# A change to a kernel

A Trainium2 kernel in raw Bass. Each change is traced through the code before it is run; then its result is given, and at the end why.

## The inputs

From the reference program:

~~~python
kernel_name = 'mk_xattn_seq_d4_seqx_r8_2e4dce'
~~~

The reference program's inputs, by name, type and shape:

~~~text
x: float32 [4, 256, 256]
ctx_2048: float32 [4, 256, 256]
mask_BxS2_bf1: bool [4, 256]
L0_xattn_ln1_w: float32 [256]
L0_xattn_ln1_b: float32 [256]
L0_xattn_ln2_w: float32 [256]
L0_xattn_ln2_b: float32 [256]
L0_xattn_maa_x: float32 [256]
L0_xattn_maa_w1: float32 [256, 160]
L0_xattn_maa_w2: float32 [5, 32, 256]
L0_xattn_maa_stack: float32 [5, 256]
L0_xattn_time_decay: float32 [256]
L0_xattn_decay_w1: float32 [256, 64]
L0_xattn_decay_w2: float32 [64, 256]
L0_xattn_faaaa: float32 [32, 8]
L0_xattn_Wr: float32 [256, 256]
L0_xattn_Wk: float32 [256, 256]
L0_xattn_Wv: float32 [256, 256]
L0_xattn_Wg: float32 [256, 256]
L0_xattn_Wo: float32 [256, 256]
L0_xattn_gn_w: float32 [256]
L0_xattn_gn_b: float32 [256]
L0_xattn_ffn_maa_k: float32 [256]
L0_xattn_ffn_maa_r: float32 [256]
L0_xattn_ffn_Wk: float32 [256, 256]
L0_xattn_ffn_Wr: float32 [256, 256]
L0_xattn_ffn_Wv: float32 [256, 256]
L1_xattn_Wq: float32 [256, 256]
L1_xattn_Wk: float32 [256, 256]
L1_xattn_Wv: float32 [256, 256]
L1_xattn_Wo: float32 [256, 256]
L1_xattn_ln_gamma: float32 [256]
L1_xattn_ln_beta: float32 [256]
L1_xattn_gate: float32 [1]
L2_xattn_ln1_w: float32 [256]
L2_xattn_ln1_b: float32 [256]
L2_xattn_ln2_w: float32 [256]
L2_xattn_ln2_b: float32 [256]
L2_xattn_maa_x: float32 [256]
L2_xattn_maa_w1: float32 [256, 160]
L2_xattn_maa_w2: float32 [5, 32, 256]
L2_xattn_maa_stack: float32 [5, 256]
L2_xattn_time_decay: float32 [256]
L2_xattn_decay_w1: float32 [256, 64]
L2_xattn_decay_w2: float32 [64, 256]
L2_xattn_faaaa: float32 [32, 8]
L2_xattn_Wr: float32 [256, 256]
L2_xattn_Wk: float32 [256, 256]
L2_xattn_Wv: float32 [256, 256]
L2_xattn_Wg: float32 [256, 256]
L2_xattn_Wo: float32 [256, 256]
L2_xattn_gn_w: float32 [256]
L2_xattn_gn_b: float32 [256]
L2_xattn_ffn_maa_k: float32 [256]
L2_xattn_ffn_maa_r: float32 [256]
L2_xattn_ffn_Wk: float32 [256, 256]
L2_xattn_ffn_Wr: float32 [256, 256]
L2_xattn_ffn_Wv: float32 [256, 256]
L3_xattn_ln1_scale: float32 [256]
L3_xattn_ln1_offset: float32 [256]
L3_xattn_wq1: float32 [256, 2048]
L3_xattn_bq1: float32 [2048]
L3_xattn_wk1: float32 [256, 2048]
L3_xattn_bk1: float32 [2048]
L3_xattn_wv1: float32 [256, 2048]
L3_xattn_bv1: float32 [2048]
L3_xattn_wo1: float32 [2048, 256]
L3_xattn_bo1: float32 [256]
L3_xattn_bias_k1: float32 [1, 1, 16, 128]
L3_xattn_bias_v1: float32 [1, 1, 16, 128]
L3_xattn_ln2_scale: float32 [256]
L3_xattn_ln2_offset: float32 [256]
L3_xattn_wq2: float32 [256, 2048]
L3_xattn_bq2: float32 [2048]
L3_xattn_wk2: float32 [256, 2048]
L3_xattn_bk2: float32 [2048]
L3_xattn_wv2: float32 [256, 2048]
L3_xattn_bv2: float32 [2048]
L3_xattn_wo2: float32 [2048, 256]
L3_xattn_bo2: float32 [256]
L3_xattn_bias_k2: float32 [1, 1, 16, 128]
L3_xattn_bias_v2: float32 [1, 1, 16, 128]
L3_xattn_ln_mlp_scale: float32 [256]
L3_xattn_ln_mlp_offset: float32 [256]
L3_xattn_w_fc1: float32 [256, 1024]
L3_xattn_b_fc1: float32 [1024]
L3_xattn_w_fc2: float32 [1024, 256]
L3_xattn_b_fc2: float32 [256]
~~~

## The kernel

This version passes the check below. Parts that the changes do not touch are left out, as marked.

~~~python
from contextlib import ExitStack
import concourse.bass as bass
from concourse import mybir
F32 = mybir.dt.float32
F32R = mybir.dt.float32r
U8 = mybir.dt.uint8
ALU = mybir.AluOpType
ACT = mybir.ActivationFunctionType
AX_X = mybir.AxisListType.X
P = 128
B, T, E = 4, 256, 256
NTOK = B * T
C = E // P
TILES = NTOK // P
HALF = 512
S = 8
EPS = 1e-5
H1, D1 = 16, 16
HPC = P // D1
# ... lines 20 to 30 left out
BQ, BK, BIASK = (BFC1 + FT + 32 * i for i in range(3))
HMASK = BIASK + 32
NVA = HMASK + HPC
# ... lines 34 to 36 left out
def build_program(nc, x_in, ctx_in, mask_in, prev_in, s0_in, const_in, wrk_in, vec_in, veca_in,
                  w1l_in, w3_in, wv_in, rows_in, bv_in, biasv_in, fc1_in, fc2_in, out):
    with ExitStack() as stack:
        def sem(name):
            return stack.enter_context(nc.semaphore(name))
        def sb(name, shape, dt=F32, where=stack):
            return where.enter_context(nc.sbuf_tensor(name, shape, dt))
# ... lines 44 to 48 left out
        CONST = sb("CONST", [P, 3, P])
        IDENT, CENTER, MEAN8 = CONST[:, 0, :], CONST[:, 1, :], CONST[:, 2, :]
        EPSC = sb("EPSC", [P, 1])
        VEC = sb("VEC", [P, 2, NV])
        VECA = sb("VECA", [P, NVA])
        PREV = sb("PREV", [P, 2, TILES])
        S0 = sb("S0", [P, S * S])
        CTh = sb("CTh", [P, C, NTOK], F32R)
        CTl = sb("CTl", [P, C, NTOK], F32R)
        KV1 = sb("KV1", [P, 2, 2048])
        K1 = KV1[:, 0, :].rearrange("p (c t) -> p c t", c=C)
        V1 = KV1[:, 1, :].rearrange("p (m d) -> p m d", m=TILES)
        W1L = sb("W1L", [P, 4, C, E])
        BFC2 = sb("BFC2", [P, E])
        CF = sb("CF", [P, T])
        with ExitStack() as scope:
            AR = sb("AR", [P, 14 * 2048 + 2056], F32, scope)
            WRK = sb("WRK", [P, NW], F32, scope)
        with ExitStack() as scope:
            Q1h = sb("Q1h", [P, C, NTOK], F32R, scope)
# ... lines 69 to 88 stand in the diff
            Hl = sb("Hl", [P, C, NTOK], F32R, scope)
            WQK = sb("WQK", [P, 2, E], F32, scope)
            WQKh = sb("WQKh", [P, 2, 2, E], F32R, scope)
            WQKl = sb("WQKl", [P, 2, 2, E], F32R, scope)
            WO3 = sb("WO3", [P, E], F32, scope)
            WOh = sb("WOh", [P, 2, E], F32R, scope)
            WOl = sb("WOl", [P, 2, E], F32R, scope)
# ... lines 96 to 98 left out
            Q3h = sb("Q3h", [P, 2, NTOK], F32R, scope)
            Q3l = sb("Q3l", [P, 2, NTOK], F32R, scope)
# ... lines 101 to 103 left out
            V3h = sb("V3h", [P, TILES, 2 * D3], F32R, scope)
            V3l = sb("V3l", [P, TILES, 2 * D3], F32R, scope)
# ... lines 106 to 148 left out
        banks = [stack.enter_context(nc.psum_tensor(f"bank{i}", [P, 512], F32)) for i in range(8)]
        ld_x, ld_c, ld_small, ld_wrk, ld_w1l, ld_mask = (sem(n) for n in (
            "ld_x", "ld_c", "ld_small", "ld_wrk", "ld_w1l", "ld_mask"))
        eps_set, gate_done = sem("eps_set"), sem("gate_done")
        ln_stats, ln_mv, ln_var, ln_root, ln_inv, ln_rows = (sem(n) for n in (
            "ln_stats", "ln_mv", "ln_var", "ln_root", "ln_inv", "ln_rows"))
        turned = sem("turned")
        x_sum = sem("x_sum")
        ct_hi, ct_lo, at_ready, k1_proj, k1_hi, k1_lo, v1_proj, v1_ready, mask_f, mask_r, mask_b = (
            sem(n) for n in ("ct_hi", "ct_lo", "at_ready", "k1_proj", "k1_hi", "k1_lo", "v1_proj",
                             "v1_ready", "mask_f", "mask_r", "mask_b"))
        xn_ready, sx_ready, xmix_ready, m1_ready, m1_tanh, mix_ready, mix_scaled, x5_ready = (
            sem(n) for n in ("xn_ready", "sx_ready", "xmix_ready", "m1_ready", "m1_tanh", "mix_ready",
                             "mix_scaled", "x5_ready"))
        proj_ready, proj_out, decay_e, gate_th, g_ready = (
            sem(n) for n in ("proj_ready", "proj_out", "decay_e", "gate_th", "g_ready"))
        moved = {n: sem(f"moved_{n}") for n in "wkvra"}
        coef_rk, coef_ready, bonus_ready, state0, outer_dve, outer_pool, scanned, read_out, summed = (
            sem(n) for n in ("coef_rk", "coef_ready", "bonus_ready", "state0", "outer_dve", "outer_pool",
                             "scanned", "read_out", "summed"))
        att_out, centered, squared, gvar, groot, ginv, gnorm, gaff, y_ready, wo_ready = (
            sem(n) for n in ("att_out", "centered", "squared", "gvar", "groot", "ginv", "gnorm", "gaff",
                             "y_ready", "wo_ready"))
# ... lines 172 to 182 stand in the diff
            sem(n) for n in ("ld_wo", "ld_aux", "ld_bo", "ld_fc1", "ld_fc2", "ld_bfc2"))
        hb_ready = sem("hb_ready")
        h_rows, h_hi, h_lo, wqk_hi, wqk_lo, wo_hi, wo_lo, wv_hi, wv_lo, key_hi, key_lo = (
            sem(n) for n in ("h_rows", "h_hi", "h_lo", "wqk_hi", "wqk_lo", "wo_hi", "wo_lo", "wv_hi", "wv_lo",
                             "key_hi", "key_lo"))
        qk_full, qk_hi, qk_lo, v_full, v_added, v_hi, v_lo, o_full, o_added = (
            sem(n) for n in ("qk_full", "qk_hi", "qk_lo", "v_full", "v_added", "v_hi", "v_lo", "o_full",
                             "o_added"))
        s3_ready, s3_max, s3_shift, p3_ready, p3_inv, p3_scaled, p3_bias, p3_turned, pt3_hi, pt3_lo = (
            sem(n) for n in ("s3_ready", "s3_max", "s3_shift", "p3_ready", "p3_inv", "p3_scaled", "p3_bias",
                             "p3_turned", "pt3_hi", "pt3_lo"))
        c3_ready, c3_hi, c3_lo = sem("c3_ready"), sem("c3_hi"), sem("c3_lo")
        pb_clear, pb_one, aux_ready, waux_out, pb_turned, pbt_out, aux_rows = (
            sem(n) for n in ("pb_clear", "pb_one", "aux_ready", "waux_out", "pb_turned", "pbt_out", "aux_rows"))
        hm_ready, fc1_ready, gelu_out, fc2_ready = (
            sem(n) for n in ("hm_ready", "fc1_ready", "gelu_out", "fc2_ready"))
        stored = sem("stored")
# ... lines 200 to 202 left out
        def ln_dve(dve, n, src):
            for m in range(TILES):
                nc.vector.bn_stats(STAT[:, m, :], src[:, m, :]).then_inc(ln_stats, 1)
            for m in range(TILES):
                dve.wait_ge(ln_stats, TILES * n + m + 1)
                nc.vector.bn_aggr(MV[:, m, :], STAT[:, m, :]).then_inc(ln_mv, 1)
            dve.wait_ge(ln_mv, TILES * (n + 1))
            nc.vector.tensor_scalar(VE[:, 0, :], MV[:, :, 1], EPS, None, ALU.add).then_inc(ln_var, 1)
            dve.wait_ge(ln_root, n + 1)
            nc.vector.reciprocal(VE[:, 2, :], VE[:, 1, :]).then_inc(ln_inv, 1)
            dve.wait_ge(ln_inv, n + 1)
            for m in range(TILES):
                nc.vector.tensor_scalar(XNT[:, m, :], src[:, m, :], MV[:, m, 0:1], VE[:, 2, m:m + 1],
                                        ALU.subtract, ALU.mult).then_inc(ln_rows, 1)
# ... lines 217 to 219 left out
        def turn(pe, src, c, hf):
            for k in range(4):
                last = nc.tensor.transpose(banks[2 * c + hf][:, k * P:(k + 1) * P],
                                           src[:, 4 * hf + k, c * P:(c + 1) * P], IDENT)
            last.then_inc(turned, 1)
        def ln_turn(pe, n):
            for hf in range(2):
                pe.wait_ge(ln_rows, TILES * n + 4 * hf + 4)
                for c in range(C):
                    turn(pe, XNT, c, hf)
# ... lines 230 to 241 stand in the diff
        PROLOGUE = [("qk", 0), ("qk", 1), ("v", 0), ("qk", 2), ("qk", 3)]
        def slots(case):
            return [[x for x in PROJ[s] if case != "last" or s < 4]
                    + ([("o", s - 3)] if case != "first" or s >= 3 else []) for s in range(8)]
        def flat(case):
            return [x for y in slots(case) for x in y]
        def earlier(line):
            step = {"qk": 8, "v": 4, "o": 8}
            return [(k, n - step[k]) for k, n in line]
        def products(case, s):
# ... lines 252 to 254 left out
            elif case == "end":
                at, before = len(PROLOGUE + flat("first") + flat("last")), flat("last")[-4:]
                line = todo = [("o", 5), ("o", 6), ("o", 7)]
            else:
                at = len(PROLOGUE) + (0 if case == "first" else len(flat("first")))
                before = PROLOGUE[-4:] if case == "first" else earlier(flat("steady")[-4:])
# ... lines 261 to 264 left out
        def wait_taken(eng, I, product):
            if product is not None:
                kind, n = product
                if kind == "qk":
                    eng.wait_ge(qk_lo, 8 * I + n + 1)
                elif kind == "v":
                    eng.wait_ge(v_added, 4 * I + n + 1)
                else:
                    eng.wait_ge(o_added, 8 * I + n + 1)
# ... lines 274 to 281 left out
        def _(sp):
# ... lines 283 to 286 left out
            sp.dma_start(W1L[:, :, :, :], w1l_in).then_inc(ld_w1l, 16)
# ... lines 288 to 308 left out
            sp.wait_ge(x_sum, 8)
# ... lines 310 to 377 left out
        def _(pe):
# ... lines 379 to 384 left out
            def rows(bank, w, rhs, pair):
                for k in range(2):
                    m = 2 * pair + k
                    for c in range(C):
                        last = nc.tensor.matmul(banks[bank][:, k * E:(k + 1) * E],
                                                rhs[:, 4 * c + m // 2, (m % 2) * P:(m % 2) * P + P],
                                                w[:, c * E:(c + 1) * E], start=(c == 0), stop=(c == C - 1))
                return last
# ... lines 393 to 407 left out
            def rwkv(li, n_ln, xs):
# ... lines 409 to 439 left out
                for q in range(4):
                    c, hf = q // 2, q % 2
                    nc.tensor.matmul(banks[4 + q][:, :], WRK[:, DW2 + P * c:DW2 + P * c + P],
                                     DT[:, hf * HALF:(hf + 1) * HALF], start=True, stop=True).then_inc(proj_ready, 1)
# ... lines 444 to 473 left out
                for pair in range(4):
                    pe.wait_ge(y_ready, 4 * (li + 1))
                    rows(pair, WRK[:, WO:WO + 512], YT, pair).then_inc(wo_ready, 1)
                pe.wait_ge(x_sum, xs + 4)
# ... lines 478 to 480 left out
                    proj(4 + q, WRK, FK, XK, q % 2, q // 2).then_inc(fk_ready, 1)
                pe.wait_ge(xkr_ready, 4 * li + 4)
                for pair in range(4):
                    rows(pair, WRK[:, FR:FR + 512], XR, pair).then_inc(fr_ready, 1)
                pe.wait_ge(fk_sq, 4 * (li + 1))
                for pair in range(4):
# ... lines 487 to 494 stand in the diff
                    qs = slice((2 * b + tt) * P, (2 * b + tt) * P + P)
                    ks = slice(b * T, (b + 1) * T)
                    for n, (q, k) in enumerate(((Q1h, KMh), (Q1h, KMl), (Q1l, KMh))):
                        last = nc.tensor.matmul(banks[g_par(j)][:, tt * T:(tt + 1) * T], q[:, c, qs],
                                                k[:, (j // 4) % 2, ks], start=(n == 0), stop=(n == 2))
# ... lines 500 to 524 stand in the diff
                for c, hf in TURN_ORDER:
                    turn(pe, X, c, hf)
                pe.wait_ge(xt_ready, 4)
                for q in range(4):
                    proj(4 + q, W1L[:, 0, :, :].rearrange("p c e -> p (c e)"), 0,
# ... lines 530 to 554 stand in the diff
            audio()
            rwkv(1, 3, 12)
            def three(out_, lh, ll, rh, rl, first, last):
                nc.tensor.matmul(out_, lh, rh, start=first, stop=False)
                nc.tensor.matmul(out_, lh, rl, start=False, stop=False)
                return nc.tensor.matmul(out_, ll, rh, start=False, stop=last)
            def product(I, kind, n, bank, before):
                wait_taken(pe, I, before)
                if kind == "qk":
# ... lines 564 to 566 left out
                    for c in range(C):
                        cs, ts = slice(c * D3, (c + 1) * D3), slice(hf * HALF, (hf + 1) * HALF)
# ... lines 569 to 588 left out
            def scores3(I, s):
                par, b, G = s // 4, s % 4, 8 * I + s
                pe.wait_ge(qk_lo, 8 * I + 4 * par + 2 * (b // 2) + 2)
                pe.wait_ge(key_lo, 2 * I + par + 1)
                for tt in range(2):
                    if not (isinstance(G, int) and G < 1):
                        pe.wait_ge(p3_ready, 2 * G - 1 + tt)
                    ts = slice((2 * b + tt) * P, (2 * b + tt + 1) * P)
                    three(banks[tt][:, 0:KEYS], Q3h[:, par, ts], Q3l[:, par, ts], K3h[:, par, b, :],
                          K3l[:, par, b, :], True, True).then_inc(s3_ready, 1)
            def turn3(I, s):
                G = 8 * I + s
# ... lines 601 to 698 left out
        def _(act):
            def context():
# ... lines 701 to 705 left out
                for i, (c, hf) in enumerate(TURN_ORDER):
                    act.wait_ge(turned, 4 + i + 1)
                    nc.scalar.activation(AT[:, 4 * c + 2 * hf:4 * c + 2 * hf + 2, :],
                                         banks[2 * c + hf][:, :].rearrange("p (b t) -> p b t", b=2), ACT.Identity,
                                         scale=VECA[:, G1 + c:G1 + c + 1],
# ... lines 711 to 718 left out
            def shifted_rows(li, n_ln, n_turn, w, b, prev):
                ln_act(act, n_ln)
                nc.scalar.copy(XN[:, :, 0], PREV[:, prev, :]).then_inc(xn_ready, 1)
                for i, (c, hf) in enumerate(TURN_ORDER):
                    act.wait_ge(turned, 4 * n_turn + i + 1)
                    nc.scalar.activation(XN[:, 4 * c + 2 * hf:4 * c + 2 * hf + 2, 1:T + 1],
                                         banks[2 * c + hf][:, :].rearrange("p (b t) -> p b t", b=2), ACT.Identity,
                                         scale=lnw(li, w, c), bias=lnw(li, b, c)).then_inc(xn_ready, 1)
# ... lines 727 to 730 left out
            def rwkv(li, n_ln, n_turn):
# ... lines 732 to 740 left out
                for q in range(4):
                    act.wait_ge(proj_ready, 22 * li + 2 + q + 1)
                    take(q, WT, ACT.Exp, bias=lnw(li, TD, q // 2)).then_inc(proj_out, 1)
                for q in range(4):
                    act.wait_ge(proj_out, 18 * li + 2 + q + 1)
                    v = WT[:, 4 * (q // 2) + 2 * (q % 2):4 * (q // 2) + 2 * (q % 2) + 2, :]
                    nc.scalar.activation(v, v, ACT.Exp, scale=-1.0).then_inc(decay_e, 1)
# ... lines 748 to 751 left out
                for q in range(4):
                    act.wait_ge(proj_ready, 22 * li + 18 + q + 1)
                    take(q, TH, ACT.Tanh, scale=0.5).then_inc(gate_th, 1)
                for k in range(S):
# ... lines 756 to 760 left out
                    nc.scalar.copy(SS[k % 2][:, :, 0], S0[:, S * k:S * k + S]).then_inc(state0, 1)
# ... lines 762 to 776 left out
                for q in range(4):
                    act.wait_ge(fk_pos, 4 * li + q + 1)
                    c, hf = q // 2, q % 2
                    sl = slice(4 * c + 2 * hf, 4 * c + 2 * hf + 2)
                    nc.scalar.activation(KK2[:, sl, :], KK[:, sl, :], ACT.Square).then_inc(fk_sq, 1)
                for pair in range(4):
                    act.wait_ge(fr_ready, 4 * li + pair + 1)
                    nc.scalar.activation(RR[:, 2 * pair:2 * pair + 2, :],
                                         banks[pair][:, :].rearrange("p (b t) -> p b t", b=2), ACT.Tanh,
                                         scale=0.5).then_inc(fr_th, 1)
            def audio():
                for i, (c, hf) in enumerate(TURN_ORDER):
                    act.wait_ge(turned, 16 + i + 1)
                    nc.scalar.copy(XT1[:, c, hf * HALF:(hf + 1) * HALF], banks[2 * c + hf][:, :]).then_inc(xt_ready, 1)
                nc.scalar.activation(GT[:, :], VECA[:, GATE:GATE + 1], ACT.Tanh).then_inc(gate_done, 1)
                for q in range(4):
# ... lines 793 to 808 stand in the diff
                    act.wait_ge(p1_turned, g + 1)
# ... lines 810 to 832 stand in the diff
            def wo_high(H, par):
                act.wait_ge(ld_wo3, 16 * (H + 1))
                if not (isinstance(H, int) and H < 2):
                    act.wait_ge(o_full, 4 * H - 4)
                nc.scalar.copy(WOh[:, par, :], WO3[:, :]).then_inc(wo_hi, 1)
            def wv_high(I):
                act.wait_ge(ld_wv, 16 * (I + 1))
                nc.scalar.copy(WVh[:, :, :], WV3[:, :, :]).then_inc(wv_hi, 1)
            def key_bias(H, par):
                act.wait_ge(hb_ready, H + 1)
                nc.scalar.copy(K3h[:, par, :, T:KEYS],
                               HB[:, par, 2:3].unsqueeze(2).to_broadcast([P, B, 2])).then_inc(key_hi, 1)
            def take_high(I, kind, n, bank, before):
                if kind == "qk":
# ... lines 847 to 849 left out
                    if n % 2 == 0:
                        nc.scalar.activation(Q3h[:, pr, hf * HALF:(hf + 1) * HALF], banks[bank][:, :], ACT.Identity,
# ... lines 852 to 856 left out
                elif kind == "v":
                    m = 2 * (n % 4)
                    act.wait_ge(v_added, 4 * I + n + 1)
                    nc.scalar.copy(V3h[:, m:m + 2, :], V3[:, n % 2, :, :]).then_inc(v_hi, 1)
# ... lines 861 to 864 left out
            def weights3(I, s):
                G = 8 * I + s
# ... lines 867 to 870 left out
                for tt in range(2):
                    nc.scalar.activation(P3[:, s % 2, tt, 0:T + 1], banks[tt][:, 0:T + 1], ACT.Exp,
                                         scale=D3 ** -0.5, bias=NS3[:, s % 2, tt:tt + 1],
                                         accum_out=RS3[:, s % 2, tt:tt + 1]).then_inc(p3_ready, 1)
            def context_high(I, s):
                act.wait_ge(c3_ready, 8 * I + s + 1)
                nc.scalar.copy(C3h[:, (s // 4) % 2, (s % 4) * T:(s % 4 + 1) * T], banks[4][:, 0:T]).then_inc(c3_hi, 1)
# ... lines 878 to 902 left out
            for a in range(2):
                if a == 0:
                    qk_high(0, 0)
                    wv_high(0)
                    key_bias(0, 0)
                act.wait_ge(aux_ready, a + 1)
                nc.scalar.copy(WAUX[0:32, :], banks[4][0:32, 0:E]).then_inc(waux_out, 1)
                if a == 0:
# ... lines 911 to 917 stand in the diff
                                         bias=VECA[:, LN3 + 4 * a + 2 + c:LN3 + 4 * a + 3 + c]).then_inc(h_rows, 1)
                    act.wait_ge(h_rows, 4 * a + i + 1)
                    nc.scalar.copy(Hh[:, c, v], HF[:, c, v]).then_inc(h_hi, 1)
                for x in products("prologue", 0):
                    take_high(8 * a, *x)
                attention_pairs(act, a, pair)
                turned_high(8 * a + 7, 7)
                context_high(8 * a + 7, 6)
                context_high(8 * a + 7, 7)
                for k in range(2):
                    act.wait_ge(pb_turned, 2 * a + k + 1)
# ... lines 929 to 935 stand in the diff
            for n in range(2 * FT):
                hf, f = n // FT, n % FT
                act.wait_ge(fc1_ready, n + 1)
                nc.scalar.activation(G3[:, f, hf * HALF:(hf + 1) * HALF], banks[4 + n % 4][:, :], ACT.Gelu,
                                     bias=VECA[:, BFC1 + f:BFC1 + f + 1]).then_inc(gelu_out, 1)
        @block.vector
        def _(dve):
            def context():
# ... lines 944 to 946 left out
                for i, (c, hf) in enumerate(TURN_ORDER):
                    dve.wait_ge(ct_hi, i + 1)
                    v = slice(hf * HALF, (hf + 1) * HALF)
                    nc.vector.tensor_tensor(CTl[:, c, v], banks[2 * c + hf][:, :], CTh[:, c, v].bitcast(F32),
                                            ALU.subtract).then_inc(ct_lo, 1)
            def add_rows(sem_, n0, first_bank):
                for pair in range(4):
                    dve.wait_ge(sem_, n0 + pair + 1)
                    nc.vector.tensor_tensor(X[:, 2 * pair:2 * pair + 2, :],
                                            banks[first_bank + pair][:, :].rearrange("p (m d) -> p m d", m=2),
                                            X[:, 2 * pair:2 * pair + 2, :], ALU.add).then_inc(x_sum, 1)
            def rwkv(li, n_ln, xs):
# ... lines 959 to 962 left out
                for c in range(C):
                    v = slice(4 * c, 4 * c + 4)
                    nc.vector.scalar_tensor_tensor(X5[2][:, v, :], SX[:, v, :], lnw(li, MAAX, c),
                                                   XN[:, v, 1:T + 1], ALU.mult, ALU.add).then_inc(xmix_ready, 1)
                for n in range(5):
                    for q in range(4):
# ... lines 969 to 975 left out
                        nc.vector.scalar_tensor_tensor(X5[n % 3][:, v, :],
                                                       banks[q][:, :].rearrange("p (b t) -> p b t", b=2),
                                                       lnw(li, STACK + 2 * MIX[n], c), SX[:, v, :], ALU.add,
                                                       ALU.mult).then_inc(mix_scaled, 1)
                for q in range(4):
# ... lines 981 to 983 left out
                    nc.vector.scalar_tensor_tensor(G2[:, v, :], TH[:, v, :], 1.0,
                                                   banks[4 + q][:, :].rearrange("p (b t) -> p b t", b=2), ALU.add,
                                                   ALU.mult).then_inc(g_ready, 1)
                for name in "kr":
                    dve.wait_ge(moved[name], 128 * (li + 1))
                for k in range(S):
                    nc.vector.scalar_tensor_tensor(RK[:, k, :], KS[:, k, :], VEC[:, li, UCOL + k:UCOL + k + 1],
                                                   RS[:, k, :], ALU.mult, ALU.mult).then_inc(coef_rk, 1)
# ... lines 992 to 995 left out
                nc.vector.tensor_tensor(T1, VS, CF[:, :].unsqueeze(1).to_broadcast([P, S, T]),
                                        ALU.mult).then_inc(bonus_ready, 1)
                dve.wait_ge(moved["w"], 128 * (li + 1))
                for k in range(S):
                    if k < S - POOL_K:
                        if k >= 2:
                            dve.wait_ge(scanned, 64 * li + 8 * (k - 1))
                        nc.vector.tensor_tensor(AK[k % 2], VS, KS[:, k, :].unsqueeze(1).to_broadcast([P, S, T]),
                                                ALU.mult).then_inc(outer_dve, 1)
# ... lines 1005 to 1015 left out
                    nc.vector.tensor_tensor(MK[k % 2], SS[k % 2][:, :, 0:T],
                                            RS[:, k, :].unsqueeze(1).to_broadcast([P, S, T]),
                                            ALU.mult).then_inc(read_out, 1)
                for q in range(4):
# ... lines 1020 to 1022 left out
                    nc.vector.reciprocal(SQ[:, v, :], SD[:, v, :]).then_inc(ginv, 1)
                    dve.wait_ge(ginv, 4 * li + q + 1)
                    nc.vector.tensor_tensor(YT[:, v, :], banks[4 + q][:, :].rearrange("p (b t) -> p b t", b=2),
                                            SQ[:, v, :], ALU.mult).then_inc(gnorm, 1)
                    dve.wait_ge(gnorm, 4 * li + q + 1)
                    nc.vector.tensor_scalar(SD[:, v, :], YT[:, v, :], lnw(li, GNW, c), lnw(li, GNB, c),
                                            ALU.mult, ALU.add).then_inc(gaff, 1)
                    dve.wait_ge(gaff, 4 * li + q + 1)
                    nc.vector.scalar_tensor_tensor(YT[:, v, :], SD[:, v, :], 0.5, G2[:, v, :], ALU.mult,
                                                   ALU.mult).then_inc(y_ready, 1)
                add_rows(wo_ready, 4 * li, 0)
                dve.wait_ge(x_sum, xs + 4)
# ... lines 1035 to 1038 left out
                for dst, col in ((XK, FMK), (XR, FMR)):
                    for c in range(C):
                        v = slice(4 * c, 4 * c + 4)
                        nc.vector.scalar_tensor_tensor(dst[:, v, :], SX[:, v, :], lnw(li, col, c),
                                                       XN[:, v, 1:T + 1], ALU.mult, ALU.add).then_inc(xkr_ready, 1)
# ... lines 1044 to 1049 left out
                for pair in range(4):
                    v = slice(2 * pair, 2 * pair + 2)
                    dve.wait_ge(fv_ready, 4 * li + pair + 1)
                    dve.wait_ge(fr_th, 4 * li + pair + 1)
                    nc.vector.scalar_tensor_tensor(FT1[:, v, :], RR[:, v, :], 1.0,
                                                   banks[4 + pair][:, :].rearrange("p (b t) -> p b t", b=2), ALU.add,
                                                   ALU.mult).then_inc(fv_mul, 1)
                    dve.wait_ge(fv_mul, 4 * li + pair + 1)
                    nc.vector.scalar_tensor_tensor(X[:, v, :], FT1[:, v, :], 0.5, X[:, v, :], ALU.mult,
                                                   ALU.add).then_inc(x_sum, 1)
            def audio():
                dve.wait_ge(ld_mask, 16)
                nc.vector.tensor_copy(MASKB[:, :], MU8[:, :]).then_inc(mask_f, 1)
                dve.wait_ge(mask_f, 1)
                nc.vector.reciprocal(MASKB[:, :], MASKB[:, :]).then_inc(mask_r, 1)
                dve.wait_ge(mask_r, 1)
                nc.vector.tensor_scalar(MASKB[:, :], MASKB[:, :], -1.0, 1.0, ALU.mult, ALU.add).then_inc(mask_b, 1)
                dve.wait_ge(mask_b, 1)
                for q in range(4):
                    v = slice((q % 2) * HALF, (q % 2 + 1) * HALF)
# ... lines 1070 to 1099 stand in the diff
                                                           NM1[:, g_par(j), tt:tt + 1]).then_inc(sc_masked, 1)
# ... lines 1101 to 1129 stand in the diff
            context()
            dve.wait_ge(ld_x, 16)
            dve.wait_ge(ld_small, 80)
            dve.wait_ge(turned, 8)
            rwkv(0, 1, 0)
            audio()
            rwkv(1, 3, 12)
            def take_low(I, kind, n, bank, before):
                if kind == "qk":
                    pr, hf = (n // 4) % 2, (n // 2) % 2
                    dve.wait_ge(qk_hi, 8 * I + n + 1)
                    if n % 2 == 0:
                        v = slice(hf * HALF, (hf + 1) * HALF)
# ... lines 1143 to 1167 left out
            def row_max(I, s):
                G = 8 * I + s
                for tt in range(2):
                    dve.wait_ge(s3_ready, 2 * G + tt + 1)
# ... lines 1172 to 1174 left out
                nc.vector.tensor_scalar(NS3[:, s % 2, :], NM3[:, s % 2, :], -D3 ** -0.5, None,
                                        ALU.mult).then_inc(s3_shift, 1)
# ... lines 1177 to 1181 left out
            def invert(I, s):
                dve.wait_ge(p3_ready, 16 * I + 2 * s + 2)
                nc.vector.reciprocal(RI3[:, s % 2, :], RS3[:, s % 2, :]).then_inc(p3_inv, 1)
            def keep_bias(I, s, a):
                b, h = s % 4, 2 * I - 16 * a + s // 4
                dve.wait_ge(p3_scaled, 16 * I + 2 * s + 2)
                nc.vector.tensor_scalar(PB[:, 2 * b:2 * b + 2, bass.ds(h, 1)], P3[:, s % 2, :, T:T + 1], 1.0,
                                        None, ALU.mult).then_inc(p3_bias, 1)
# ... lines 1190 to 1194 left out
            def head_biases(H, par):
                nc.vector.tensor_scalar(HB[:, par, :], VECA[:, BQ:HMASK].rearrange("p (w h) -> p w h", w=3)
                                        [:, :, bass.ds(H, 1)], 1.0, None, ALU.mult).then_inc(hb_ready, 1)
# ... lines 1198 to 1202 left out
            for a in range(2):
# ... lines 1204 to 1242 left out
                dve.wait_ge(x_sum, 20 + 4 * a)
# ... lines 1244 to 1270 left out
                for pair in range(4):
                    dve.wait_ge(aux_rows, 4 * a + pair + 1)
                    nc.vector.tensor_tensor(X[:, 2 * pair:2 * pair + 2, :],
                                            banks[(0, 1, 4, 5)[pair]][:, :].rearrange("p (m d) -> p m d", m=2),
                                            X[:, 2 * pair:2 * pair + 2, :], ALU.add).then_inc(x_sum, 1)
            dve.wait_ge(x_sum, 28)
# ... lines 1277 to 1279 left out
            nc.vector.tensor_tensor(X[:, :, :], X[:, :, :], BFC2[:, :].unsqueeze(1).to_broadcast([P, TILES, E]),
                                    ALU.add).then_inc(x_sum, 1)
            dve.wait_ge(x_sum, 29)
            add_rows(fc2_ready, 0, 0)
        @block.gpsimd
        def _(pool):
            def rwkv(li):
                for n in range(5):
                    for q in range(4):
                        c, hf = q // 2, q % 2
                        v = slice(4 * c + 2 * hf, 4 * c + 2 * hf + 2)
                        pool.wait_ge(mix_scaled, 20 * li + 4 * n + q + 1)
                        nc.gpsimd.tensor_tensor(X5[n % 3][:, v, :], X5[n % 3][:, v, :], XN[:, v, 1:T + 1],
                                                ALU.add).then_inc(x5_ready, 1)
                for name in "kv":
                    pool.wait_ge(moved[name], 128 * (li + 1))
                for k in range(S - POOL_K, S):
                    pool.wait_ge(scanned, 64 * li + 8 * (k - 1))
# ... lines 1298 to 1316 stand in the diff
            def qk_low(H, par):
                pool.wait_ge(wqk_hi, H + 1)
                nc.gpsimd.tensor_tensor(WQKl[:, par, :, :], WQK[:, :, :], WQKh[:, par, :, :].bitcast(F32),
                                        ALU.subtract).then_inc(wqk_lo, 1)
            def wo_low(H, par):
                pool.wait_ge(wo_hi, H + 1)
                nc.gpsimd.tensor_tensor(WOl[:, par, :], WO3[:, :], WOh[:, par, :].bitcast(F32),
# ... lines 1324 to 1333 left out
            def scale(I, s):
                pool.wait_ge(p3_inv, 8 * I + s + 1)
                for tt in range(2):
                    nc.gpsimd.tensor_tensor(P3[:, s % 2, tt, 0:T + 1], P3[:, s % 2, tt, 0:T + 1],
                                            RI3[:, s % 2, tt:tt + 1].to_broadcast([P, T + 1]),
                                            ALU.mult).then_inc(p3_scaled, 1)
# ... lines 1340 to 1430 left out
~~~

## The check

Each version is built for the chip and then run in the instruction-level simulator with its race detector on. The run must end, and the outputs must be finite and agree with the reference within bounds. A version can fail by a data race, a semaphore race, a deadlock, NaN or inf, wrong values, a read of memory that it has not written, or a refusal by the build. The simulator fills memory that was never written with NaN and refuses most reads of bytes that still belong to an earlier tile.

## Change 1, to the kernel above

~~~diff
--- before.py
+++ after.py
@@ -69,20 +69,21 @@
             Q1l = sb("Q1l", [P, C, NTOK], F32R, scope)
             KMh = sb("KMh", [P, 2, NTOK], F32R, scope)
             KMl = sb("KMl", [P, 2, NTOK], F32R, scope)
-            XT1 = sb("XT1", [P, C, NTOK], F32, scope)
             MU8 = sb("MU8", [P, B * T], U8, scope)
             MASKB = sb("MASKB", [P, B * T], F32, scope)
-            SM = sb("SM", [P, 2, 2, T], F32, scope)
-            P1 = sb("P1", [P, 2, 2, T], F32, scope)
+            P1R = sb("P1R", [P, 4 * 2 * T], F32, scope)
             PT1 = sb("PT1", [P, 2, 2, T], F32, scope)
+            VM = sb("VM", [P, 2, TILES, P], F32, scope)
+            ZV = sb("ZV", [P, TILES, D1], F32, scope)
             NM1 = sb("NM1", [P, 2, 2], F32, scope)
             NS1 = sb("NS1", [P, 2, 2], F32, scope)
-            RS1 = sb("RS1", [P, 2, TILES], F32, scope)
-            RI1 = sb("RI1", [P, 2, TILES], F32, scope)
-            AO = sb("AO", [P, TILES, E], F32, scope)
-            AOT = sb("AOT", [P, C, NTOK], F32, scope)
+            RS1 = sb("RS1", [P, 2, 2], F32, scope)
+            RI1 = sb("RI1", [P, 2, 2], F32, scope)
             GT = sb("GT", [P, 1], F32, scope)
             CARRY = sb("CARRY", [P, 1], F32, scope)
+        P1 = P1R[:, :].rearrange("p (n k t) -> p n k t", n=4, k=2)
+        XT1 = P1R[:, :].rearrange("p (c t) -> p c t", c=C)
+        AOT = XT1
         with ExitStack() as scope:
             HF = sb("HF", [P, C, NTOK], F32, scope)
             Hh = sb("Hh", [P, C, NTOK], F32R, scope)
@@ -172,11 +173,11 @@
         xkr_ready, fk_ready, fk_pos, fk_sq, fr_ready, fr_th, fv_ready, fv_mul = (
             sem(n) for n in ("xkr_ready", "fk_ready", "fk_pos", "fk_sq", "fr_ready", "fr_th", "fv_ready",
                              "fv_mul"))
-        xt_ready, q1_proj, q1_hi, q1_lo, km_hi, km_lo = (
-            sem(n) for n in ("xt_ready", "q1_proj", "q1_hi", "q1_lo", "km_hi", "km_lo"))
-        sc_ready, sc_masked, sc_max, p1_ready, p1_turned, pt_dve, pt_act, pv_done, o_inv, o_out = (
-            sem(n) for n in ("sc_ready", "sc_masked", "sc_max", "p1_ready", "p1_turned", "pt_dve", "pt_act",
-                             "pv_done", "o_inv", "o_out"))
+        xt_ready, q1_proj, q1_hi, q1_lo, km_hi, km_lo, vm_clear, vm_ready = (
+            sem(n) for n in ("xt_ready", "q1_proj", "q1_hi", "q1_lo", "km_hi", "km_lo", "vm_clear", "vm_ready"))
+        sc_ready, sc_masked, sc_max, p1_ready, p1_inv, p1_scaled, p1_turned, pt_out, pv_done = (
+            sem(n) for n in ("sc_ready", "sc_masked", "sc_max", "p1_ready", "p1_inv", "p1_scaled", "p1_turned",
+                             "pt_out", "pv_done"))
         ao_turned, out1_ready = sem("ao_turned"), sem("out1_ready")
         ld_wqk, ld_wo3, ld_wv, ld_bv = (sem(n) for n in ("ld_wqk", "ld_wo3", "ld_wv", "ld_bv"))
         ld_wo, ld_aux, ld_bo, ld_fc1, ld_fc2, ld_bfc2 = (
@@ -230,12 +231,6 @@
         TURN_ORDER = [(c, hf) for hf in range(2) for c in range(C)]
         def g_par(j):
             return j % 2
-        def wait_pt(eng, i, j):
-            h, b = 2 * i + j // 4, j % 4
-            if b == 0:
-                eng.wait_ge(pt_dve, h + 1)
-            else:
-                eng.wait_ge(pt_act, 3 * h + b)
         PRODUCT_BANKS = (3, 5, 6, 7)
         PROJ = [[("v", 1), ("qk", 4)], [("v", 2), ("qk", 5)], [("v", 3), ("qk", 6)], [("qk", 7)], [("qk", 8)],
                 [("qk", 9)], [("qk", 10)], [("v", 4), ("qk", 11)]]
@@ -487,8 +482,8 @@
                     rows(4 + pair, WRK[:, FV:FV + 512], KK2, pair).then_inc(fv_ready, 1)
             def unit_scores(i, j, c):
                 g, h, b = 8 * i + j, 2 * i + j // 4, j % 4
-                if b == 0:
-                    pe.wait_ge(km_lo, h + 1)
+                if b in (0, 2):
+                    pe.wait_ge(km_lo, 2 * h + 1 + b // 2)
                 if not (isinstance(i, int) and g < 2):
                     pe.wait_ge(sc_max, g - 1)
                 for tt in range(2):
@@ -500,25 +495,25 @@
                 last.then_inc(sc_ready, 1)
             def unit_turn(i, j):
                 g = 8 * i + j
-                pe.wait_ge(p1_ready, g + 1)
+                pe.wait_ge(p1_scaled, g + 1)
                 if not (isinstance(g, int) and g < 2):
-                    wait_pt(pe, i, j - 2)
+                    pe.wait_ge(pt_out, g - 1)
                 for ss in range(2):
                     for tt in range(2):
                         last = nc.tensor.transpose(banks[2 + g_par(j)][:, ss * T + tt * P:ss * T + (tt + 1) * P],
-                                                   P1[:, g_par(j), tt, ss * P:(ss + 1) * P], IDENT)
+                                                   P1[:, j % 4, tt, ss * P:(ss + 1) * P], IDENT)
                 last.then_inc(p1_turned, 1)
-            def unit_values(i, j):
+            def unit_values(i, j, c):
                 g, h, b = 8 * i + j, 2 * i + j // 4, j % 4
-                wait_pt(pe, i, j)
-                if b == 0 and not (isinstance(h, int) and h < 2):
-                    pe.wait_ge(o_out, h - 1)
-                for tt in range(2):
-                    for ss in range(2):
-                        last = nc.tensor.matmul(banks[4 + (j // 4) % 2][:, (2 * b + tt) * D1:(2 * b + tt + 1) * D1],
-                                                PT1[:, g_par(j), ss, tt * P:(tt + 1) * P],
-                                                V1[:, 2 * b + ss, bass.ds(D1 * h, D1)], start=(ss == 0),
-                                                stop=(ss == 1))
+                first = isinstance(h, int) and h % HPC == 0
+                if b == 0:
+                    pe.wait_ge(vm_ready, 2 * h + 2)
+                pe.wait_ge(pt_out, g + 1)
+                for ss in range(2):
+                    last = nc.tensor.matmul(banks[4 + 2 * c + b // 2][:, (b % 2) * T:(b % 2 + 1) * T],
+                                            VM[:, (j // 4) % 2, 2 * b + ss, :],
+                                            PT1[:, g_par(j), ss, :], start=(first and ss == 0), stop=(ss == 1),
+                                            skip_group_check=True)
                 last.then_inc(pv_done, 1)
             def audio():
                 pe.wait_ge(x_sum, 8)
@@ -530,25 +525,25 @@
                          XT1[:, :, :].rearrange("p c (b t) -> p (c b) t", b=B), q % 2, q // 2).then_inc(q1_proj, 1)
                 pe.wait_ge(q1_lo, 4)
                 def body(i, c):
+                    c_before = 0 if isinstance(i, int) and i == 4 else c
                     for j in range(8):
                         unit_scores(i, j, c)
-                        if not (isinstance(i, int) and 8 * i + j < 1):
-                            unit_turn(i, j - 1)
                         if not (isinstance(i, int) and 8 * i + j < 2):
-                            unit_values(i, j - 2)
-                body(0, 0)
-                for c in range(2):
-                    with pe.Fori(1 if c == 0 else 4, 4 * c + 4) as i:
+                            unit_turn(i, j - 2)
+                        if not (isinstance(i, int) and 8 * i + j < 3):
+                            unit_values(i, j - 3, c_before if j < 3 else c)
+                for c in range(C):
+                    body(4 * c, c)
+                    with pe.Fori(4 * c + 1, 4 * c + 4) as i:
                         body(i, c)
+                unit_turn(8, -2)
+                unit_values(8, -3, 1)
                 unit_turn(8, -1)
-                unit_values(8, -2)
-                unit_values(8, -1)
-                pe.wait_ge(o_out, H1)
-                for c, hf in TURN_ORDER:
-                    turn(pe, AO, c, hf)
+                unit_values(8, -2, 1)
+                unit_values(8, -1, 1)
                 pe.wait_ge(ao_turned, 4)
                 for pair in range(4):
-                    rows(4 + pair, W1L[:, 3, :, :].rearrange("p c e -> p (c e)"),
+                    rows(pair, W1L[:, 3, :, :].rearrange("p c e -> p (c e)"),
                          AOT[:, :, :].rearrange("p c (b t) -> p (c b) t", b=B), pair).then_inc(out1_ready, 1)
             context()
             rwkv(0, 1, 0)
@@ -793,16 +788,12 @@
                     act.wait_ge(q1_proj, q + 1)
                     nc.scalar.copy(Q1h[:, q // 2, (q % 2) * HALF:(q % 2 + 1) * HALF], banks[4 + q][:, :]).then_inc(q1_hi, 1)
                 def weights(i, j):
-                    g, b = 8 * i + j, j % 4
+                    g = 8 * i + j
                     act.wait_ge(sc_max, g + 1)
-                    if not (isinstance(g, int) and g < 2):
-                        act.wait_ge(p1_turned, g - 1)
-                    if b == 0 and not (isinstance(g, int) and g < 8):
-                        act.wait_ge(o_inv, 2 * i + j // 4 - 1)
                     for tt in range(2):
-                        last = nc.scalar.activation(P1[:, g_par(j), tt, :], SM[:, g_par(j), tt, :], ACT.Exp,
+                        last = nc.scalar.activation(P1[:, j % 4, tt, :], P1[:, j % 4, tt, :], ACT.Exp,
                                                     scale=D1 ** -0.5, bias=NS1[:, g_par(j), tt:tt + 1],
-                                                    accum_out=RS1[:, (j // 4) % 2, 2 * b + tt:2 * b + tt + 1])
+                                                    accum_out=RS1[:, g_par(j), tt:tt + 1])
                     last.then_inc(p1_ready, 1)
                 def take_turned(i, j):
                     g = 8 * i + j
@@ -810,23 +801,25 @@
                     if not (isinstance(g, int) and g < 2):
                         act.wait_ge(pv_done, g - 1)
                     nc.scalar.copy(PT1[:, g_par(j), :, :],
-                                   banks[2 + g_par(j)][:, :].rearrange("p (s t) -> p s t", s=2)).then_inc(pt_act, 1)
+                                   banks[2 + g_par(j)][:, :].rearrange("p (s t) -> p s t", s=2)).then_inc(pt_out, 1)
                 def body(i):
                     for j in range(8):
+                        if not (isinstance(i, int) and 8 * i + j < 2):
+                            take_turned(i, j - 2)
                         weights(i, j)
-                        if (j - 1) % 4 and not (isinstance(i, int) and 8 * i + j < 1):
-                            take_turned(i, j - 1)
                 body(0)
                 with act.Fori(1, 8) as i:
                     body(i)
+                take_turned(8, -2)
                 take_turned(8, -1)
-                for i, (c, hf) in enumerate(TURN_ORDER):
-                    act.wait_ge(turned, 20 + i + 1)
-                    nc.scalar.copy(AOT[:, c, hf * HALF:(hf + 1) * HALF], banks[2 * c + hf][:, :]).then_inc(ao_turned, 1)
+                for q in range(4):
+                    act.wait_ge(pv_done, 4 * H1 - 2 + 2 * (q % 2) if q >= 2 else 2 * H1)
+                    nc.scalar.copy(AOT[:, q // 2, (q % 2) * HALF:(q % 2 + 1) * HALF],
+                                   banks[4 + q][:, :]).then_inc(ao_turned, 1)
             context()
             rwkv(0, 1, 2)
             audio()
-            rwkv(1, 3, 6)
+            rwkv(1, 3, 5)
             def qk_high(H, par):
                 act.wait_ge(ld_wqk, 16 * (H + 1))
                 nc.scalar.copy(WQKh[:, par, :, :], WQK[:, :, :]).then_inc(wqk_hi, 1)
@@ -911,7 +904,7 @@
                     qk_high(1, 1)
                 ln_act(act, 5 + a)
                 for i, (c, hf) in enumerate(TURN_ORDER):
-                    act.wait_ge(turned, 32 + 4 * a + i + 1)
+                    act.wait_ge(turned, 28 + 4 * a + i + 1)
                     v = slice(hf * HALF, (hf + 1) * HALF)
                     nc.scalar.activation(HF[:, c, v], banks[2 * c + hf][:, :], ACT.Identity,
                                          scale=VECA[:, LN3 + 4 * a + c:LN3 + 4 * a + c + 1],
@@ -929,7 +922,7 @@
                     nc.scalar.copy(PBT[0:32, k * HALF:(k + 1) * HALF], banks[2 + k][0:32, :]).then_inc(pbt_out, 1)
             ln_act(act, 7)
             for i, (c, hf) in enumerate(TURN_ORDER):
-                act.wait_ge(turned, 40 + i + 1)
+                act.wait_ge(turned, 36 + i + 1)
                 nc.scalar.activation(HM3[:, c, hf * HALF:(hf + 1) * HALF], banks[2 * c + hf][:, :], ACT.Identity,
                                      scale=VECA[:, LN3 + 8 + c:LN3 + 9 + c],
                                      bias=VECA[:, LN3 + 10 + c:LN3 + 11 + c]).then_inc(hm_ready, 1)
@@ -1070,30 +1063,36 @@
                     dve.wait_ge(q1_hi, q + 1)
                     nc.vector.tensor_tensor(Q1l[:, q // 2, v], banks[4 + q][:, :], Q1h[:, q // 2, v].bitcast(F32),
                                             ALU.subtract).then_inc(q1_lo, 1)
-                def keys_low(h, par, c):
+                nc.vector.memset(VM[:, :, :, :], 0.0).then_inc(vm_clear, 1)
+                nc.vector.memset(ZV[:, :, :], 0.0).then_inc(vm_clear, 1)
+                def values_in(h, par, c):
+                    if not (isinstance(h, int) and h < 2):
+                        dve.wait_ge(pv_done, 4 * h - 4)
+                    else:
+                        dve.wait_ge(vm_clear, 2)
+                    for value, k in ((ZV[:, :, :], (h - 2) % HPC if isinstance(h, int) else h - 2 - HPC * c),
+                                     (V1[:, :, bass.ds(D1 * h, D1)], h - HPC * c)):
+                        nc.vector.tensor_scalar(VM[:, par, :, bass.ds(D1 * k, D1)], value, 1.0, None,
+                                                ALU.mult).then_inc(vm_ready, 1)
+                def keys_high(h, par, c):
+                    nc.vector.tensor_scalar(KMh[:, par, :], K1[:, c, :], VECA[:, bass.ds(HMASK + h - 8 * c, 1)],
+                                            None, ALU.mult).then_inc(km_hi, 1)
+                def keys_low(h, par, c, hf):
+                    v = slice(hf * HALF, (hf + 1) * HALF)
                     dve.wait_ge(km_hi, h + 1)
-                    nc.vector.scalar_tensor_tensor(KMl[:, par, :], K1[:, c, :],
+                    nc.vector.scalar_tensor_tensor(KMl[:, par, v], K1[:, c, v],
                                                    VECA[:, bass.ds(HMASK + h - 8 * c, 1)],
-                                                   KMh[:, par, :].bitcast(F32), ALU.mult,
+                                                   KMh[:, par, v].bitcast(F32), ALU.mult,
                                                    ALU.subtract).then_inc(km_lo, 1)
-                def head_out(i, jh):
-                    h, par = 2 * i + jh, jh % 2
-                    dve.wait_ge(pv_done, 4 * h + 4)
-                    nc.vector.reciprocal(RI1[:, par, :], RS1[:, par, :]).then_inc(o_inv, 1)
-                    dve.wait_ge(o_inv, h + 1)
-                    nc.vector.tensor_tensor(AO[:, :, bass.ds(D1 * h, D1)],
-                                            banks[4 + par][:, 0:TILES * D1].rearrange("p (m d) -> p m d", m=TILES),
-                                            RI1[:, par, :].unsqueeze(2).to_broadcast([P, TILES, D1]),
-                                            ALU.mult).then_inc(o_out, 1)
                 def body(i, c, c_next, last=False):
                     for j in range(8):
                         g, b = 8 * i + j, j % 4
                         dve.wait_ge(sc_ready, g + 1)
-                        if not (isinstance(g, int) and g < 2):
-                            dve.wait_ge(p1_ready, g - 1)
+                        if not (isinstance(g, int) and g < 4):
+                            dve.wait_ge(p1_turned, g - 3)
                         nc.vector.memset(CARRY[:, :], 0.0)
                         for tt in range(2):
-                            nc.vector.tensor_tensor_reduce(SM[:, g_par(j), tt, :],
+                            nc.vector.tensor_tensor_reduce(P1[:, j % 4, tt, :],
                                                            banks[g_par(j)][:, tt * T:(tt + 1) * T],
                                                            MASKB[:, b * T:(b + 1) * T], 1.0, MOST_NEGATIVE,
                                                            ALU.add, ALU.max,
@@ -1101,29 +1100,29 @@
                         dve.wait_ge(sc_masked, 2 * g + 2)
                         nc.vector.tensor_scalar(NS1[:, g_par(j), :], NM1[:, g_par(j), :], -D1 ** -0.5, None,
                                                 ALU.mult).then_inc(sc_max, 1)
-                        if b == 1:
-                            dve.wait_ge(p1_turned, g)
-                            if not (isinstance(g, int) and g < 3):
-                                dve.wait_ge(pv_done, g - 2)
-                            nc.vector.tensor_copy(PT1[:, g_par(j - 1), :, :],
-                                                  banks[2 + g_par(j - 1)][:, :].rearrange("p (s t) -> p s t", s=2)
-                                                  ).then_inc(pt_dve, 1)
-                            if not (last and j == 5):
-                                keys_low(2 * i + j // 4 + 1, (j // 4 + 1) % 2, c if j == 1 else c_next)
-                        if b == 2 and not (isinstance(i, int) and 2 * i + j // 4 < 1):
-                            head_out(i, j // 4 - 1)
-                keys_low(0, 0, 0)
-                body(0, 0, 0)
-                for c in range(2):
-                    with dve.Fori(1 if c == 0 else 4, 4 * c + 3) as i:
+                        if b == 0:
+                            values_in(2 * i + j // 4, j // 4, c)
+                        if b and not (last and j > 4):
+                            h, par, c_ = 2 * i + j // 4 + 1, (j // 4 + 1) % 2, c if j < 4 else c_next
+                            if b == 1:
+                                keys_high(h, par, c_)
+                            else:
+                                keys_low(h, par, c_, b - 2)
+                        dve.wait_ge(p1_ready, g + 1)
+                        nc.vector.reciprocal(RI1[:, g_par(j), :], RS1[:, g_par(j), :]).then_inc(p1_inv, 1)
+                keys_high(0, 0, 0)
+                keys_low(0, 0, 0, 0)
+                keys_low(0, 0, 0, 1)
+                for c in range(C):
+                    body(4 * c, c, c)
+                    with dve.Fori(4 * c + 1, 4 * c + 3) as i:
                         body(i, c, c)
                     body(4 * c + 3, c, 1, c == 1)
-                head_out(8, -1)
                 dve.wait_ge(gate_done, 1)
                 for pair in range(4):
                     dve.wait_ge(out1_ready, pair + 1)
                     nc.vector.scalar_tensor_tensor(X[:, 2 * pair:2 * pair + 2, :],
-                                                   banks[4 + pair][:, :].rearrange("p (m d) -> p m d", m=2),
+                                                   banks[pair][:, :].rearrange("p (m d) -> p m d", m=2),
                                                    GT[:, 0:1], X[:, 2 * pair:2 * pair + 2, :], ALU.mult,
                                                    ALU.add).then_inc(x_sum, 1)
                 dve.wait_ge(x_sum, 12)
@@ -1298,19 +1297,14 @@
                     nc.gpsimd.tensor_tensor(AK[k % 2], VS, KS[:, k, :].unsqueeze(1).to_broadcast([P, S, T]),
                                             ALU.mult).then_inc(outer_pool, 1)
             def audio():
-                def keys_high(h, par, c):
-                    if not (isinstance(h, int) and h < 2):
-                        pool.wait_ge(sc_ready, 4 * h - 4)
-                    nc.gpsimd.tensor_tensor(KMh[:, par, :], K1[:, c, :],
-                                            VECA[:, bass.ds(HMASK + h - 8 * c, 1)].to_broadcast([P, NTOK]),
-                                            ALU.mult).then_inc(km_hi, 1)
-                pool.wait_ge(x_sum, 8)
-                keys_high(0, 0, 0)
-                keys_high(1, 1, 0)
-                for c in range(2):
-                    with pool.Fori(1 if c == 0 else 4, 4 * c + 4) as i:
-                        keys_high(2 * i, 0, c)
-                        keys_high(2 * i + 1, 1, c)
+                def scale(i, j):
+                    pool.wait_ge(p1_inv, 8 * i + j + 1)
+                    nc.gpsimd.tensor_tensor(P1[:, j % 4, :, :], P1[:, j % 4, :, :],
+                                            RI1[:, g_par(j), :].unsqueeze(2).to_broadcast([P, 2, T]),
+                                            ALU.mult).then_inc(p1_scaled, 1)
+                with pool.Fori(0, 8) as i:
+                    for j in range(8):
+                        scale(i, j)
             rwkv(0)
             audio()
             rwkv(1)
~~~

### Trace

1. Hunks in order.
- Buffers: XT1, SM, P1, AO and AOT go. P1R (4 slots of 512 fp32) carries P1, XT1 and AOT. VM (2 x 8 x 128) and ZV are new. RS1 and RI1 become [P,2,2].
- Semaphores: vm_clear, vm_ready, p1_inv, p1_scaled and pt_out come in. pt_dve, pt_act, o_inv and o_out go, with `wait_pt`.
- PE: scores wait on km_lo twice per head. Turns wait on p1_scaled and pt_out. Values use VM as the stationary operand and accumulate heads in banks 4..7. The AO turn is dropped, and the output rows move to banks 0..3.
- ACT: the exp is in place in P1, every turned unit is copied, and AOT comes from banks 4..7. The `turned` constants drop by 4.
- DVE: values_in, keys_high, keys_low in halves, and a reciprocal per unit.
- Pool: it scales P1.

2. Space. The old scope had about 18,700 fp32 per partition. The new one has 4*2048 + 256 + 1024 + 2048 + 1024 + 2048 + 128, about 14,720. It shrinks and stays below AR's 30,728, so WRK is not reached. The line that loads MU8 is left out.

3. `turned` counts. Before: context 8, first rwkv 16, audio 20, AO 24. The AO turn adds 4 no longer, so rwkv(1) starts at 20 = 4*5, and the later waits at 28, 32 and 36 match 28 + 4a and 36.

4. P1 slots. Does DVE overwrite slot g%4 too early? `dve.wait_ge(p1_turned, g - 3)` covers unit g-4, the slot's last reader. For g = 0..3 the old content is XT1, read by the q1 projections; DVE has passed `q1_hi` up to 4, which follows `q1_proj`. ACT's in-place exp waits sc_max g+1. Pool waits p1_inv g+1, which follows p1_ready g+1. PE waits p1_scaled g+1. The chain is closed.

5. Two-slot statistics. RI1 at unit g replaces that of g-2, which Pool reads. DVE first waits p1_ready g+1. ACT issued `take_turned(g-2)` before it, which waited p1_turned g-1, and PE's turn waited p1_scaled g-1, so Pool has finished. RS1 at g is written after sc_max g+1, which DVE issues after reciprocal g-2. NS1 at g follows p1_ready g-1.

6. Could the loops lock? Take g = 8.
- PE issues scores 8 (sc_max 7; km_lo 5 for h = 2, produced at unit 6), turn 6 (p1_scaled 7, pt_out 5) and values 5.
- DVE needs sc_ready 9 and p1_turned 5, that is turn 4, at PE position 6.
- values_in(2) needs pv_done 4, values 3 at PE position 6.
- ACT's take_turned 6 needs p1_turned 7 and pv_done 5, that is values 4 at PE position 7, which waits vm_ready 4, from DVE unit 4.
- ACT weights 8 then frees DVE. Every wait points backwards. At the tail, turn 62, values 61, turn 63, values 62 and 63 match ACT's last two takes.

7. Keys. KMh[par] for head h is written in unit 4(h-1)+1, after sc_ready for that unit, so head h-2's scores have finished. km_lo 2h+1 covers columns 0:512 (b = 0,1), and 2h+2 covers b = 2,3. Both keys_low halves wait km_hi h+1, so KMh is covered too.

8. VM contents. h = 0 clears block 6 and fills block 0; h = 2 clears 0 and fills 2; h = 8 clears 6 and fills 0. The symbolic form h-2-8c is used only for h >= 8c+2, hence never negative. pv_done 4h-4 covers head h-2. So VM for head h has values only in columns 16k..16k+15 and zeros elsewhere, and each output must sum over eight heads in PSUM. The writer of V1 stands in left-out context lines; the long rwkv between it and this read passes through all engines.

9. The accumulation flags. `start=(first and ss == 0)` with `first` true for h = 0 and 8, output `banks[4 + 2 * c + b // 2][:, (b % 2) * T:(b % 2 + 1) * T]`. Does each bank get exactly one start? Head 0:
- unit 0 (b=0): bank 4, columns 0:256, ss=0 start, ss=1 adds. Bits of columns 0:256 are set.
- unit 1 (b=1): bank 4, columns 256:512, ss=0 again start=True.

The PSUM page of the Trainium skill says that such a matmul clears the written bits of the whole 2 KiB bank on the quadrants it writes, not only of its own columns, and leaves the data. The bits of columns 0:256 are now clear on all 128 partitions, since M = 128. Unit 1 then sets those of 256:512.

10. Head 1, unit 4 (b=0): VM[:,1,0,:], start=False, columns 0:256. The bits are clear, so the matmul overwrites. Its stationary operand is zero outside columns 16..31, so partitions 0..15, head 0's result for batch 0, become 0. Units 5, 9 and so on at b=1 add correctly, because no start follows in that bank. Bank 5 behaves alike: unit 3's start clears unit 2's bits, and head 1's unit 6 wipes head 0 for batch 2. With c=1, body(4,1) does the same for head 8 in banks 6 and 7 (i = 4 is an int, so `first` holds).

11. Can anything save the sums? `skip_group_check=True` silences a check and changes no bits. No later instruction writes head 0 again, and nothing reads the bank before ACT's AOT copy. The passing code's several starts per bank were harmless because each group finished before the next and was never added to later. Here the group stays open over eight heads.

12. The end. ACT's AOT waits: q = 0,1 at 32 (head 7 done), q = 2 at 62 (unit 61, b=1), q = 3 at 64. AOT slot q overlays P1 slot q, after p1_turned 64. PE reads on ao_turned 4 and writes banks 0..3, whose readers are finished through pt_out 64 and p1_scaled 64. No bank is shared at once. In AOT, heads 0 and 8 are zero for batches 0 and 2, finite.

13. Reach. The wrong AOT goes through W1L and is scaled by tanh of the gate into X, then on to the output. The gate's size is not printed; a gate near zero would hide the loss. Two heads of 16 in half the batches is otherwise a coarse error.

14. Forecast. Slots, order, counts and operands all close. The only fault is certain on every schedule: the second start in each of banks 4..7 clears the first half's bits, and the next head overwrites instead of adding. The expected result is a run that ends with finite but wrong outputs.

Verdict before the run: it gives wrong values (chance of passing: 8 in 100).

### Result

The version passed the check.

## Why change 1 passed

A near version deadlocked:

~~~text
DeadlockException: Deadlock detected!
simulate(): machine quiescent with 76 timeline(s) still parked — deadlock:
  core 0 I-110: parked on SemWait { wait: SyncWait { sync_type: semaphore, id: 137, ant_name: Some("decay_e"), wait_mode: sem_ge_imm, wait_value: Some(8), wait_reg: None }, receive_overhead_ns: 0 }
  core 0 I-1376: parked on SemWait { wait: SyncWait { sync_type: semaphore, id: 129, ant_name: Some("xmix_ready"), wait_mode: sem_ge_imm, wait_value: Some(4), wait_reg: None }, receive_overhead_ns: 29 }
[cut]
~~~

From that version to this one:

~~~diff
--- before.py
+++ after.py
@@ -820,5 +820,5 @@
             rwkv(0, 1, 2)
             audio()
-            rwkv(1, 3, 6)
+            rwkv(1, 3, 5)
             def qk_high(H, par):
                 act.wait_ge(ld_wqk, 16 * (H + 1))
@@ -905,5 +905,5 @@
                 ln_act(act, 5 + a)
                 for i, (c, hf) in enumerate(TURN_ORDER):
-                    act.wait_ge(turned, 32 + 4 * a + i + 1)
+                    act.wait_ge(turned, 28 + 4 * a + i + 1)
                     v = slice(hf * HALF, (hf + 1) * HALF)
                     nc.scalar.activation(HF[:, c, v], banks[2 * c + hf][:, :], ACT.Identity,
@@ -923,5 +923,5 @@
             ln_act(act, 7)
             for i, (c, hf) in enumerate(TURN_ORDER):
-                act.wait_ge(turned, 40 + i + 1)
+                act.wait_ge(turned, 36 + i + 1)
                 nc.scalar.activation(HM3[:, c, hf * HALF:(hf + 1) * HALF], banks[2 * c + hf][:, :], ACT.Identity,
                                      scale=VECA[:, LN3 + 8 + c:LN3 + 9 + c],
~~~

The easiest place to break was the running count on `turned`. The change removes the PE loop `turn(pe, AO, c, hf)`, which added 4. By the code, context ends at 8, the first `rwkv` at 16 and the audio turn at 20, so the next turn reaches 24. ACT's `rwkv(1, 3, 5)` asks for 4*5+i+1, that is 21 to 24. The later waits, `28 + 4 * a + i + 1` and `36 + i + 1`, move down by the same 4.

The near version kept `rwkv(1, 3, 6)`, which asks for 25 to 28 while PE stands at 24. The message fits: `xmix_ready` 4 and `decay_e` 8 are second-`rwkv` totals (2 and 4 increments per call). The root `turned` wait is not in the uncut lines, but the waits on `turned` are all that differs between the version that deadlocked and the one that passed. The deciding rule is from the code: a removed increment must leave every later absolute wait.

The PSUM start is not explained by the run. The skill page on PSUM has a start clear written bits over the whole bank on the written quadrants, so heads 0 and 8 would be lost for batches 0 and 2. The pass disagrees with a visible loss. Either the simulator clears less, or the unprinted gate and bounds hide the loss; neither is shown. The chip is not run.

The trace in hindsight. Steps 9 to 11 carried the forecast: from `start=(first and ss == 0)` for b=0 and then b=1 in one bank they took it that a start clears bits over the whole bank. That is the chip rule of the PSUM page, and the code's start flags match the trace's recount, so the hazard on a chip stands. What was unchecked was whether this check would show it. Step 13 named the escape, a small `GT` from `ACT.Tanh` multiplying the whole result before it joins `X`, and then dismissed it as "a coarse error" with no size for the gate or bound. Step 14's "certain" covers the bit state under the page's rule, not a failed comparison; the printed code only shows that the gate stood between them.

Step 3 was right and closes exactly the near version's deadlock. The sums in step 2, the slot order in steps 4 and 5 and the unit counts in steps 6 and 12 also recount correctly. The passing version still has the suspect starts.

To carry over. When a change removes a producer loop on a cumulative semaphore, recount every later absolute wait on it. When it keeps accumulation groups open in two halves of one PSUM bank, check the starts against the bank-wide clear, and treat a simulator pass as no proof for the chip.
